# A change to a kernel

A Trainium2 kernel in raw Bass. Each change is traced through the code before it is run; then its result is given, and at the end why.

## The inputs

The reference program's inputs, by name, type and shape:

~~~text
L0_attn_u: float32 [2, 2048, 128]
L0_attn_in_proj_w: float32 [642, 128]
L0_attn_conv_w: float32 [384, 4]
L0_attn_conv_b: float32 [384]
L0_attn_conv_w_bw: float32 [384, 4]
L0_attn_conv_b_bw: float32 [384]
L0_attn_dt_bias: float32 [2]
L0_attn_dt_bias_bw: float32 [2]
L0_attn_A_log: float32 [2]
L0_attn_A_b_log: float32 [2]
L0_attn_D: float32 [2]
L0_attn_D_b: float32 [2]
L0_attn_norm_w: float32 [256]
L0_attn_out_proj_w: float32 [128, 256]
L0_ffn_gate_w: float32 [8, 128]
L0_ffn_gate_b: float32 [8]
L0_ffn_expert_bias: float32 [8]
L0_ffn_w1: float32 [8, 128, 512]
L0_ffn_b1: float32 [8, 512]
L0_ffn_w2: float32 [8, 512, 128]
L0_ffn_b2: float32 [8, 128]
L0_c: float32 [2, 128]
L0_wmod: float32 [128, 768]
~~~

## The kernel

This version passes the check below. Parts that the changes do not touch are left out, as marked.

~~~python
from contextlib import ExitStack
import numpy as np
import concourse.bass as bass
from concourse import mybir
F32 = mybir.dt.float32
BF16 = mybir.dt.bfloat16
ALU = mybir.AluOpType
ACT = mybir.ActivationFunctionType
AX_X = mybir.AxisListType.X
P = 128
B, L, DM = 2, 2048, 128
NH, HD, NS = 2, 128, 64
# ... lines 13 to 17 left out
TPB = L // P
BT = 4
BLK = BT * P
NBLK = TPB // BT
NG = 3
STEPS = 2 * NBLK
CHUNKS = STEPS * BT
# ... lines 25 to 38 left out
NSTEP = B * STEPS
NCH = B * CHUNKS
# ... lines 41 to 43 left out
LAST = NSTEP - 1
# ... lines 45 to 48 left out
def chunk_of(Q):
    b, q = divmod(Q, CHUNKS)
# ... lines 51 to 60 left out
def out_at(S, lag):
    b, s = divmod(S - lag, STEPS)
    if S < lag:
        return None
    if s > NBLK:
        return NBLK * b + s - NBLK - 1
    return NBLK * b - 1 if s == 0 and b >= 1 else None
# ... lines 68 to 70 left out
NORM_AT = {(2, 2): 0, (3, 0): 1, (3, 2): 2, (4, 0): 3}
# ... lines 72 to 74 left out
def side_order():
# ... lines 76 to 87 left out
    yield ("erow", 0)
    for S in range(NSTEP):
        A, A1, g, g1, g2 = proj_at(S), gate_at(S), out_at(S, 0), out_at(S, 1), out_at(S, 2)
        b, s = divmod(S, STEPS)
        nxt = b + 1 if b + 1 < B else None
        for j in range(BT):
            if S == LAST:
                for key in ((("lg", g2),), (("yT", g, 0), ("yT", g, 1), ("rk", g2)), (("o", g), ("h2", g1)),
# ... lines 96 to 101 left out
            if g2 is not None and j == 0:
                yield ("lg", g2)
# ... lines 104 to 108 left out
            if A1 is not None and j == 2:
                yield ("z", A1, 0)
            if g2 is not None and j == 2:
                yield ("rk", g2)
            if g is not None and j == 3:
                yield ("o", g)
            if A1 is not None and j == 3:
                yield ("z", A1, 1)
            if g1 is not None and j == 3:
                yield ("h2", g1)
            if nxt is not None:
                if (s, j) in STEPSIZE_AT:
# ... lines 121 to 129 stand in the diff
                ("rk", last)):
        yield key
USE = {}
for _key in side_order():
    USE[_key] = len(USE)
LATE = 1000
for _bank, _key in enumerate((("yT", B * NBLK - 1, 1), ("o", B * NBLK - 1, 0), ("o", B * NBLK - 1, 1))):
    USE[_key] = LATE + _bank
def build(nc, u, w_xbc, w_zdt, conv_w, conv_b, dt_bias, a_log, d_skip, norm_w, w_out, gate_w, gate_b,
          w1, w2, b2, c_t, wmod, out):
    ctx = ExitStack()
    with ctx:
# ... lines 142 to 145 left out
        bank = [ctx.enter_context(nc.psum_tensor(f"bank{i}", [P, 512], F32)) for i in range(8)]
        NQ = 2 * NH * TPB
        W = NH * TPB
# ... lines 149 to 163 left out
        row = sb("row", [P, B, 4, DM])
# ... lines 165 to 208 left out
        e0rep = sb("e0rep", [P, 2, 3, W])
        er = sb("er", [3 * W, 2 * P])
        esplit = sb("esplit", [3 * W, 2, 2 * P], BF16)
        eparts = sb("eparts", [3 * W, B, 2, P], BF16)
# ... lines 213 to 283 left out
        s_eparts = sem("s_eparts")
# ... lines 285 to 300 left out
        s_ys = sem("s_ys")
# ... lines 302 to 305 left out
        s_yz = sem("s_yz")
# ... lines 307 to 385 left out
        def side(u):
            return bank[u - LATE] if u >= LATE else bank[6 + u % 2]
        def full(u):
            return s_lfull[u - LATE] if u >= LATE else s_full[u % 2]
        def free(u):
            return s_lfree[u - LATE] if u >= LATE else s_free[u % 2]
# ... lines 392 to 397 left out
        def wait_full(eng, u):
            eng.wait_ge(full(u), 1 if u >= LATE else u // 2 + 1)
        def wait_free(eng, u):
            eng.wait_ge(free(u), 1 if u >= LATE else u // 2 + 1)
# ... lines 402 to 415 left out
        def _(sp_):
# ... lines 417 to 437 left out
            sp_.wait_ge(s_tap, HALO * NH * NSTEP)
            sp_.wait_ge(s_tapb, HALO * NSTEP)
            sp_.dma_start(w2s[:, :, :, :], w2).then_inc(s_wf, 16)
            sp_.wait_ge(s_yz, NCH)
# ... lines 442 to 473 left out
        def _(pool):
# ... lines 475 to 510 left out
            for c in range(3):
                pv = pick[c * W:(c + 1) * W, :, :].rearrange("k t (h n) -> k t h n", h=NH)
# ... lines 513 to 553 left out
            def decay_rows(Q):
                b, d, t = chunk_of(Q)
                if Q % CHUNKS == 0:
# ... lines 557 to 564 left out
            def norms(b, d, t0, t1, squares):
                hold(pool, s_sq, squares)
# ... lines 567 to 571 left out
            def forward_norms(g, j0=0, j1=BT):
                b, i = divmod(g, NBLK)
                norms(b, 0, BT * i + j0, BT * i + j1, CHUNKS * b + TPB + BT * i + j1)
            def table_constants():
                hold(pool, s_tap, HALO * NH * NSTEP)
                hold(pool, s_tapb, HALO * NSTEP)
# ... lines 578 to 592 left out
            def second_norm(g):
# ... lines 594 to 600 left out
                pool.tensor_tensor(rows[:, r:r + BT, 0:DM], rows[:, r:r + BT, 0:DM],
                                   row[:, b, 2, :].unsqueeze(1).broadcast_to([P, BT, DM]), ALU.mult).then_inc(s_h2a, 1)
            def shift(g):
                b, r = g // NBLK, (g % RB) * BT
                hold(pool, s_h2a, g + 1)
                pool.tensor_tensor(rows[:, r:r + BT, 0:DM], rows[:, r:r + BT, 0:DM],
                                   row[:, b, 1, :].unsqueeze(1).broadcast_to([P, BT, DM]), ALU.add).then_inc(s_h2, 1)
# ... lines 608 to 615 left out
            def scatter(g):
                hold(pool, s_h2, g + 1)
                if g == LASTG:
                    wait_free(pool, USE["o", g, 0])
                    wait_free(pool, USE["o", g, 1])
                else:
                    wait_free(pool, USE["o", g])
                hold_dma(pool, s_pos, g + 1)
                for j in range(BT):
                    k = (g % RB) * BT + j
                    pool.indirect_dma_start(routed[:, :], bass.IndirectOffsetOnAxis(ap=rowat[:, k, :].bitcast(mybir.dt.uint32), axis=0),
                                            rows[:, k, :], None).then_inc(s_scat[g % RB], 16)
            def cut_b2():
                hold(pool, s_b2in, 16)
                pool.memset(b2one[:, :], 0.0).then_inc(s_b2, 1)
                pool.tensor_copy(b2p[:, :, :], b2r[:, :, :]).then_inc(s_b2, 1)
                hold(pool, s_b2, 2)
                pool.tensor_tensor(b2r[:, :, :], b2r[:, :, :], b2p[:, :, :], ALU.subtract).then_inc(s_b2, 1)
                hold(pool, s_b2, 3)
                pool.tensor_copy(b2p[32:64, :, :], b2r[32:64, :, :]).then_inc(s_b2, 1)
                pool.tensor_copy(b2p[64:96, :, :], b2r[64:96, :, :]).then_inc(s_b2, 1)
                hold(pool, s_b2, 5)
                pool.tensor_tensor(b2r[64:96, :, :], b2r[64:96, :, :], b2p[64:96, :, :], ALU.subtract).then_inc(s_b2, 1)
                hold(pool, s_b2, 6)
                pool.tensor_copy(b2p[64:96, :, :], b2r[64:96, :, :]).then_inc(s_b2, 1)
                for k in range(3):
                    pool.memset(b2one[32 * k:32 * k + 1, :], 1.0).then_inc(s_b2, 1)
                hold(pool, s_b2, 10)
            for Q in range(LA):
                decay_rows(Q)
            raw_bc_there(1)
            taps_bc(1, 2)
            taps_bc(1, 1)
            for Q in range(NCH):
                S, j = divmod(Q, BT)
                b, s = divmod(S, STEPS)
                g, g1, g2 = out_at(S, 0), out_at(S, 1), out_at(S, 2)
                nxt = b + 1 if b + 1 < B else None
                if j == 0 and g is not None:
# ... lines 655 to 662 stand in the diff
                    reciprocal_deviation(NBLK * nxt + RSTD_AT[s, j])
                if j == 1 and g1 is not None:
                    second_deviation(g1)
                    if g1 < TAILG:
                        second_norm(g1)
                if j == 2 and g1 is not None:
                    if g1 < TAILG:
                        shift(g1)
                    numbers(g1)
                if j == 2 and S + 2 < NSTEP:
                    raw_bc_there(S + 2)
# ... lines 674 to 681 stand in the diff
                    if j == 2:
                        forward_norms(LASTG, 0, 2)
                        scatter(g2)
# ... lines 685 to 692 stand in the diff
            numbers(LASTG)
            scatter(LASTG - 1)
            scatter(LASTG)
            def token_numbers(s):
                hold(pool, s_rb[s % RR], 16 * (s // RR + 1))
                if s >= 4:
                    hold(pool, s_out[s % 4], 16 * (s // 4))
                pool.tensor_copy(tok[:, s % 4, :], rr[:, s % RR, 2 * DM:2 * DM + 1]).then_inc(s_tok, 1)
            def put(s):
                hold(pool, s_ob, s + 1)
                hold(pool, s_tok, s + 1)
                pool.indirect_dma_start(out_rows, bass.IndirectOffsetOnAxis(ap=tok[:, s % 4, :].bitcast(mybir.dt.uint32), axis=0),
# ... lines 705 to 713 left out
        def _(act):
            act.wait_ge(s_mod, 32)
            act.activation(csil[:, :], ct_in[:, :], ACT.Silu).then_inc(s_csil, 1)
            def modulate(A):
# ... lines 718 to 723 left out
                act.activation(hT[:, NBLK - 1 - i, :], side(u)[:, :], ACT.Identity, bias=modc[:, 0, b:b + 1],
                               scale=modc[:, 1, b:b + 1]).then_inc(free(u), 1)
            def keep_raw(A, g):
# ... lines 727 to 730 left out
                act.activation(raw[:, g, c0:c0 + BLK], side(u)[:, :], ACT.Copy).then_inc(free(u), 1)
            def tanh_z(A, m):
# ... lines 733 to 737 left out
                act.activation(zt[:, :], side(u)[:, :], ACT.Tanh, scale=0.5).then_inc(s_zt, 1)
            def softplus_exp(b):
                act.wait_ge(s_spe, b * 4 + 1)
                act.activation(sp[:, 2, :], sp[:, 1, :], ACT.Exp, scale=-1.0).then_inc(s_spe, 1)
            def softplus_log(b):
                act.wait_ge(s_spe, b * 4 + 3)
                act.activation(sp[:, 4, :], sp[:, 3, :], ACT.Ln).then_inc(s_spe, 1)
            def decay_tables(b):
                u = USE["pfx", b]
                wait_full(act, u)
                act.activation(etab[:, b, :, :], side(u)[:, 0:2 * NQ].rearrange("p (k c) -> p k c", k=2), ACT.Exp)
# ... lines 749 to 754 stand in the diff
                if S >= 1:
                    act.wait_ge(s_bc, S)
                act.activation(accb[:, :], raw[:, NH, at_raw(b, k):at_raw(b, k) + BLK], ACT.Identity,
                               bias=cb[:, d, NH:NG], scale=cw[:, d, NH, KC - 1:KC]).then_inc(s_tap0b, 1)
            def tap0_x(S, g):
                b, d, k = step_of(S)
                X = NH * S + g
                wait_free(act, USE["raw", NBLK * b + NBLK - 1 - k, g])
                if X >= 1:
                    act.wait_ge(s_gx, X)
                act.activation(bank[1][:, :], raw[:, g, at_raw(b, k):at_raw(b, k) + BLK], ACT.Identity,
# ... lines 766 to 771 left out
            def tanh_x(S, g):
                if S >= 2:
                    act.wait_ge(s_sk, BT * (S - 1))
                act.wait_ge(s_tap, HALO * (NH * S + g + 1))
                act.activation(cx[:, S % 2, g, :], bank[1][:, :], ACT.Tanh).then_inc(s_th, 1)
            def keep_b(S):
                act.wait_ge(s_bc, S + 1)
                if S >= 2:
                    act.wait_ge(s_sg, BT * (S - 1))
                act.activation(bb[0:NS, S % 2, :], cc[0:NS, S % 2, :], ACT.Copy).then_inc(s_bb, 1)
            def c_over_b(S):
                act.wait_ge(s_bb, S + 1)
                act.activation(cc[0:NS, S % 2, :], cc[NS:2 * NS, S % 2, :], ACT.Copy).then_inc(s_cc, 1)
            def tokens_major(Q):
                b, d, t = chunk_of(Q)
                act.wait_ge(s_tx, Q + 1)
                if Q % CHUNKS == 0:
                    act.wait_ge(s_a, b + 1)
                    wait_free(act, USE["pfx", b])
                if Q >= TM:
                    act.wait_ge(s_ys, Q - TM + 1)
                for h in range(NH):
                    act.activation(xt[:, Q % TM, h * HD:(h + 1) * HD], bank[0][:, h * HD:(h + 1) * HD], ACT.Copy,
                                   scale=dtv[:, b, col(d, h, t)])
                for h in range(NH):
                    last = act.activation(bs[:, Q % TM, h, h, :], bank[0][:, DI:DI + NS], ACT.Copy,
                                          scale=etab[:, b, 1, col(d, h, t)])
                last.then_inc(s_xt, 1)
            def decays(Q):
                act.wait_ge(s_sg, Q + 1)
                if Q >= 2:
                    act.wait_ge(s_m, Q - 1)
                act.activation(es[:, Q % 2, :, :], bank[2 + Q % 2][:, 0:DI].rearrange("p (h i) -> p h i", h=NH),
                               ACT.Exp).then_inc(s_e, 1)
# ... lines 806 to 808 left out
            def squares(Q):
                b, d, t = chunk_of(Q)
                act.wait_ge(s_yz, Q + 1)
                if Q >= 1:
                    act.wait_ge(s_sq, Q)
                act.activation(junk[:, :], gated(Q), ACT.Square, accum_out=ssq[:, b, d, t:t + 1]).then_inc(s_sq, 1)
            def forward(g, j0=0, j1=BT):
                b, i = divmod(g, NBLK)
                act.wait_ge(s_rn, b * (NBLK + 1) + i + 2 + j0 // 2)
                for j in range(j0, j1):
                    last = act.activation(yzf[:, g % 2, j, :], yzf[:, g % 2, j, :], ACT.Copy,
                                          scale=rn[:, b, 0, BT * i + j:BT * i + j + 1])
                last.then_inc(s_y1, 1)
            def out_T(g, m):
# ... lines 823 to 826 left out
                act.activation(yT[:, 2 * m:2 * m + 2, :], side(u)[:, :].rearrange("p (j c) -> p j c", j=2),
                               ACT.Copy).then_inc(free(u), 1)
            def second_T(g):
# ... lines 830 to 833 left out
                act.activation(h2c[:, :, :], side(u)[:, :].rearrange("p (j c) -> p j c", j=BT),
                               ACT.Copy).then_inc(free(u), 1)
# ... lines 836 to 850 left out
            act.wait_ge(s_pmod, 2)
            for b in range(B):
                last = act.activation(row[:, b, :, :], bank[2 + b][:, :].rearrange("p (k c) -> p k c", k=4), ACT.Copy)
            last.then_inc(s_row, 1)
            tanh_z(0, 0)
            tanh_z(0, 1)
            tanh_x(0, 0)
            softplus_exp(0)
            softplus_log(0)
            tap0_x(0, 1)
            tanh_bc(0)
# ... lines 862 to 912 stand in the diff
                    keep_raw(A, 0)
# ... lines 914 to 919 stand in the diff
                        out_T(g, 1)
                    if j == 2:
                        forward(LASTG, 0, 2)
                        second_T(g1)
                    continue
                if g is not None and j == 2:
                    out_T(g, 0)
                    out_T(g, 1)
                if A1 is not None and j == 2:
                    tanh_z(A1, 0)
                if A1 is not None and j == 3:
                    tanh_z(A1, 1)
                if g1 is not None and j == 3:
                    second_T(g1)
                if nxt is not None:
                    if (s, j) in MOD_AT:
# ... lines 936 to 944 stand in the diff
            second_T(LASTG - 1)
            second_T(LASTG)
            act.wait_ge(s_nexti, 1)
            act.wait_ge(s_fill0, NFILL0)
            pad_rows(act, ACT_PADS, s_pad_act)
            def rows_T(s):
                act.wait_ge(s_eT, s + 1)
                if s >= 2:
                    act.wait_ge(s_h1, s - 1)
                act.activation(hTs[:, s % 2, :], bank[s % 2][:, 0:P], ACT.Copy).then_inc(s_eTc, 1)
            def rectify_low(s):
# ... lines 956 to 971 left out
        def _(pe):
            def turn(A):
                u = USE["xT", A]
                take(pe, u)
                for j in range(BT):
                    pe.wait_ge(s_xn, BT * A + j + 1)
                    last = pe.transpose(side(u)[:, j * P:(j + 1) * P], xn[:, j, :], ident[:, :])
                last.then_inc(full(u), 1)
            def step_sizes(b):
# ... lines 981 to 984 left out
                for t in range(TPB):
                    last = pe.matmul(side(u)[:, NDT * t:NDT * (t + 1)], hT[:, t // BT, (t % BT) * P:(t % BT + 1) * P],
                                     wz[:, DI:ZW], start=True, stop=True)
                last.then_inc(full(u), 1)
            def some_step_sizes(b, i):
# ... lines 990 to 992 left out
                for j in range(BT):
                    last = pe.matmul(side(u)[:, NDT * j:NDT * (j + 1)], hT[:, NBLK - 1 - i, j * P:(j + 1) * P],
                                     wz[:, DI:ZW], start=True, stop=True)
                last.then_inc(full(u), 1)
            def sums(b):
# ... lines 998 to 1000 left out
                for d in range(2):
                    for k, m in enumerate((incl[:, d, :], strict[:, d, :])):
                        pe.matmul(side(u)[:, k * NQ + d * W:k * NQ + (d + 1) * W], m, av[:, b, d * W:(d + 1) * W],
                                  start=True, stop=True)
                    for h in range(NH):
                        last = pe.matmul(side(u)[h * NS:(h + 1) * NS, 2 * NQ + d * TPB:2 * NQ + (d + 1) * TPB],
                                         ones[:, 0:NS], av[:, b, d * W + h * TPB:d * W + (h + 1) * TPB],
                                         start=True, stop=True)
                last.then_inc(full(u), 1)
            def start_rows(b):
                u = USE["erow", b]
                take(pe, u)
                pe.wait_ge(s_rep, b + 1)
                for d in range(2):
                    last = pe.transpose(side(u)[0:3 * W, d * P:(d + 1) * P], e0rep[:, d].rearrange("p c k -> p (c k)"),
                                        ident[:, :])
                last.then_inc(full(u), 1)
            def project(A, g):
# ... lines 1019 to 1021 left out
                pe.matmul(side(u)[:, :], wx[:, g * P:(g + 1) * P], hT[:, NBLK - 1 - A % NBLK, :],
                          start=True, stop=True).then_inc(full(u), 1)
            def project_z(A, m):
                u = USE["z", A, m]
                take(pe, u)
                for j in range(2):
                    c0 = (2 * m + j) * P
                    last = pe.matmul(side(u)[:, j * DI:(j + 1) * DI], hT[:, NBLK - 1 - A % NBLK, c0:c0 + P], wz[:, 0:DI],
                                     start=True, stop=True)
                last.then_inc(full(u), 1)
            def prepare(Q):
                b, d, t = chunk_of(Q)
                S, j = divmod(Q, BT)
                c0 = (t % BT) * P
                tx, sg = bank[0], bank[2 + Q % 2]
# ... lines 1037 to 1044 stand in the diff
                    pe.transpose(tx[:, h * HD:(h + 1) * HD], cx[:, S % 2, h, c0:c0 + P], ident[:, :])
                pe.transpose(tx[:, DI:DI + P], bb[:, S % 2, c0:c0 + P], ident[:, :]).then_inc(s_tx, 1)
                if Q >= 2:
# ... lines 1048 to 1053 stand in the diff
                pe.wait_ge(s_L, Q + 1)
                for h in range(NH):
                    last = pe.matmul(sg[:, h * P:(h + 1) * P], lseg[:, Q % LA, h, :], incl[:, d, :],
                                     start=False, stop=True, skip_group_check=True)
                last.then_inc(s_sg, 1)
                if Q >= 2:
                    pe.wait_ge(s_S, Q - 1)
                    pe.wait_ge(s_yz, Q - 1)
                for h in range(NH):
                    last = pe.matmul(bank[4 + Q % 2][:, h * HD:(h + 1) * HD], cx[:, S % 2, h, c0:c0 + P],
                                     skip[:, d * NH + h, :], start=(h == 0), stop=False, skip_group_check=True)
                last.then_inc(s_sk, 1)
            def scan(Q):
# ... lines 1067 to 1080 left out
                pe.matmul(ys[:, 0:DI], cs[:, Q % 2, :], st[:, Q % 2, :], start=False, stop=True,
                          skip_group_check=True).then_inc(s_ys, 1)
            def y_turn(g, m):
# ... lines 1084 to 1086 left out
                for j in range(2):
                    for h in range(NH):
                        last = pe.transpose(side(u)[:, j * DI + h * P:j * DI + (h + 1) * P],
                                            yzf[:, g % 2, 2 * m + j, h * P:(h + 1) * P], ident[:, :])
                last.then_inc(full(u), 1)
            def out_proj(g, m=None):
# ... lines 1093 to 1097 left out
                for j in range(BT) if m is None else (2 * m, 2 * m + 1):
                    for h in range(NH):
                        last = pe.matmul(side(u)[:, j * DM:(j + 1) * DM], yT[:, j, h * P:(h + 1) * P],
                                         won[:, g // NBLK, h, :], start=(h == 0), stop=(h == NH - 1))
                last.then_inc(full(u), 1)
            def h2_turn(g):
# ... lines 1104 to 1106 left out
                for j in range(BT):
                    last = pe.transpose(side(u)[:, j * P:(j + 1) * P], rows[:, (g % RB) * BT + j, 0:DM], ident[:, :])
                last.then_inc(full(u), 1)
            def logits(g):
# ... lines 1111 to 1113 left out
                for j in range(BT):
                    last = pe.matmul(side(u)[:, j * NE:(j + 1) * NE], h2c[:, j, :], gw[:, :], start=True, stop=True)
                last.then_inc(full(u), 1)
            def ranks(g):
# ... lines 1118 to 1122 left out
                sums_of = side(u)[:, 0:V].rearrange("p (j e) -> p j e", j=BT)
                pe.matmul(side(u)[:, 0:V], strictb[:, :], hv, start=True, stop=False, skip_group_check=True)
# ... lines 1125 to 1128 left out
                for j in range(BT):
                    last = pe.matmul(side(u)[:, V:V + NE], onesb[:, :], hot[:, g % 2, j, :], start=(j == 0),
# ... lines 1131 to 1160 left out
            for Q in range(NCH):
                S, j = divmod(Q, BT)
                b, s = divmod(S, STEPS)
                A, A1, g, g1, g2 = proj_at(S), gate_at(S), out_at(S, 0), out_at(S, 1), out_at(S, 2)
                nxt = b + 1 if b + 1 < B else None
                if Q + 1 < NCH:
                    prepare(Q + 1)
                scan(Q)
                if S == LAST:
                    if j == 0:
                        logits(g2)
                    if j == 1:
                        y_turn(g, 0)
                        y_turn(g, 1)
                        ranks(g2)
# ... lines 1176 to 1185 left out
                if g2 is not None and j == 0:
                    logits(g2)
# ... lines 1188 to 1193 left out
                    project_z(A1, 0)
                if g2 is not None and j == 2:
                    ranks(g2)
                if g is not None and j == 3:
                    out_proj(g)
                if A1 is not None and j == 3:
                    project_z(A1, 1)
                if g1 is not None and j == 3:
                    h2_turn(g1)
                if nxt is not None:
                    if (s, j) in STEPSIZE_AT:
# ... lines 1205 to 1213 stand in the diff
            y_turn(LASTG, 1)
            out_proj(LASTG, 1)
            h2_turn(LASTG - 1)
            logits(LASTG - 1)
            ranks(LASTG - 1)
            h2_turn(LASTG)
            logits(LASTG)
            ranks(LASTG)
            pe.wait_ge(s_yz, NCH)
            for key in (("o", LASTG, 0), ("o", LASTG, 1), ("h2", LASTG), ("lg", LASTG), ("rk", LASTG)):
                wait_free(pe, USE[key])
# ... lines 1225 to 1271 left out
        def _(dve):
# ... lines 1273 to 1303 left out
            def normed(A):
                b, i = divmod(A, NBLK)
                k = NBLK - 1 - i
                dve.wait_ge(s_rstd, A + 1)
                dve.wait_ge(s_mv, A + 1)
                if A >= 1:
                    wait_full(dve, USE["xT", A - 1])
                for j in range(BT):
                    dve.tensor_scalar(xn[:, j, :], xs[:, b * TPB + k * BT + j, :], mv[:, j, 0:1], rstd[:, j:j + 1],
                                      ALU.subtract, ALU.mult).then_inc(s_xn, 1)
            def gate_z(A, m):
# ... lines 1315 to 1319 left out
                dve.scalar_tensor_tensor(out=zs[:, t0:t0 + 2, :].rearrange("p t c -> p (t c)"), in0=zt[:, :],
                                         scalar=1.0, in1=side(u)[:, :], op0=ALU.add,
                                         op1=ALU.mult).then_inc(free(u), 1)
# ... lines 1323 to 1328 left out
            def softplus_arg(b):
                u = USE["dt", b]
                wait_full(dve, u)
                dt_cols = side(u)[:, 0:NDT * TPB].rearrange("p (t h) -> p h t", h=NH)
                for d in range(2):
                    last = dve.tensor_tensor(sp[:, 0, d * W:(d + 1) * W].rearrange("p (h t) -> p h t", h=NH),
                                             dt_cols, biasb[:, d * NH:(d + 1) * NH, :], ALU.add)
                last.then_inc(free(u), 1)
                wait_free(dve, u)
                softplus_size(b)
            def some_softplus_arg(b, i):
# ... lines 1340 to 1342 left out
                dt_cols = side(u)[:, 0:NDT * BT].rearrange("p (t h) -> p h t", h=NH)
                for d in range(2):
                    last = dve.tensor_tensor(sp[:, 0, d * W:(d + 1) * W].rearrange("p (h t) -> p h t", h=NH)[:, :, t0:t0 + BT],
                                             dt_cols, biasb[:, d * NH:(d + 1) * NH, t0:t0 + BT], ALU.add)
                last.then_inc(free(u), 1)
# ... lines 1348 to 1352 left out
            def softplus_one(b):
                dve.wait_ge(s_spe, b * 4 + 2)
                dve.tensor_scalar(sp[:, 3, :], sp[:, 2, :], 1.0, None, ALU.add).then_inc(s_spe, 1)
# ... lines 1356 to 1366 left out
                link(dve.tensor_tensor(dtv[:, b, :], sp[:, 4, :], sp[:, 0, :], ALU.add))
                dve.tensor_tensor(av[:, b, :], dtv[:, b, :], ab[:, :, :].rearrange("p k t -> p (k t)"),
                                  ALU.mult).then_inc(s_a, 1)
            def decay_copies(b):
                wait_free(dve, USE["pfx", b])
                for c in range(3):
                    last = dve.tensor_copy(e0rep[:, :, c, :], etab[:, b, 0, :].rearrange("p (d k) -> p d k", d=2))
                last.then_inc(s_rep, 1)
            nsp = [0]
            def split(ins):
                nsp[0] += 1
# ... lines 1378 to 1389 stand in the diff
                dve.tensor_copy(ep[W:2 * W, :], esplit[W:2 * W, 1, :])
                split(dve.tensor_tensor(er[:, :], er[:, :], esplit[:, 1, :], ALU.subtract))
                dve.tensor_copy(ep[2 * W:3 * W, :], er[2 * W:3 * W, :]).then_inc(s_eparts, 1)
            def tap_x(S, g, k):
                b, d, blk = step_of(S)
                X = NH * S + g
                c0 = at_raw(b, blk) + (k - HALO) * (1 - 2 * d)
                if k == HALO - 1:
                    dve.wait_ge(s_tap0, X + 1)
                else:
                    dve.wait_ge(s_tap, HALO * X + HALO - 1 - k)
# ... lines 1401 to 1416 left out
            def mix(Q):
# ... lines 1418 to 1421 left out
                if Q >= 2:
                    dve.wait_ge(s_ys, Q - 1)
# ... lines 1424 to 1429 left out
            def carry(Q):
                b, d, t = chunk_of(Q)
                dve.wait_ge(s_ys, Q + 1)
# ... lines 1433 to 1439 left out
            def gate_y(Q):
                b, d, t = chunk_of(Q)
                S, j = divmod(Q, BT)
                if d == 1 and b >= 1 and j == 0 and S % STEPS == 1:
                    dve.wait_ge(s_ysum, 2 * NBLK * b)
                if d == 0 and j == 0:
                    g = NBLK * b + S % STEPS - NBLK
                    if g >= 2:
                        wait_free(dve, USE["yT", g - 2, 0])
                        wait_free(dve, USE["yT", g - 2, 1])
                if d == 1 and j == 0:
                    A = NBLK * b + S % STEPS
                    wait_free(dve, USE["z", A, 0])
                    wait_free(dve, USE["z", A, 1])
                dst = yzb[:, at_yzb(b, t), :] if d else yzf[:, S % 2, t % BT, :]
                dve.tensor_tensor(dst, bank[4 + Q % 2][:, 0:DI], zs[:, at_zs(b, t), :], ALU.mult).then_inc(s_yz, 1)
            def both(g, j0=0, j1=BT):
                b, i = divmod(g, NBLK)
                dve.wait_ge(s_y1, g + 1 + j0 // 2)
                for j in range(j0, j1):
                    t = BT * i + j
                    last = dve.scalar_tensor_tensor(out=yzf[:, g % 2, j, :], in0=yzb[:, at_yzb(b, t), :],
                                                    scalar=rn[:, b, 1, t:t + 1], in1=yzf[:, g % 2, j, :],
                                                    op0=ALU.mult, op1=ALU.add)
                    if j % 2 == 1:
                        last.then_inc(s_ysum, 1)
            def residual(g, m=None):
                a, r = g % 2, (g % RB) * BT
# ... lines 1468 to 1472 left out
                dve.tensor_tensor(rows[:, r + j0:r + j1, DM:2 * DM],
                                  side(u)[:, j0 * DM:j1 * DM].rearrange("p (j c) -> p j c", c=DM),
                                  xs[:, BT * g + j0:BT * g + j1, :], ALU.add).then_inc(free(u), 1)
# ... lines 1476 to 1487 left out
            def second_norm(g):
# ... lines 1489 to 1496 left out
                dve.tensor_tensor(rows[:, r:r + BT, 0:DM], rows[:, r:r + BT, 0:DM],
                                  row[:, b, 2, :].unsqueeze(1).broadcast_to([P, BT, DM]), ALU.mult).then_inc(s_h2a, 1)
                dve.wait_ge(s_h2a, g + 1)
                dve.tensor_tensor(rows[:, r:r + BT, 0:DM], rows[:, r:r + BT, 0:DM],
                                  row[:, b, 1, :].unsqueeze(1).broadcast_to([P, BT, DM]), ALU.add).then_inc(s_h2, 1)
# ... lines 1502 to 1505 left out
            def choose(g):
# ... lines 1507 to 1512 left out
                dve.tensor_tensor(lg[:, :, :], side(u)[:, 0:BT * NE].rearrange("p (j e) -> p j e", j=BT),
                                  gb_sum[:, :].unsqueeze(1).broadcast_to(wide), ALU.add).then_inc(free(u), 1)
# ... lines 1515 to 1523 left out
            def place(g):
# ... lines 1525 to 1529 left out
                rank = side(u)[:, 0:V].rearrange("p (j e) -> p j e", j=BT)
                step(g, dve.tensor_tensor(nextrow[:, 1 - a, :], side(u)[:, V:V + NE], nextrow[:, a, :], ALU.add), 5)
                dve.tensor_tensor(pos[:, :, :], rank, nextrow[:, a, :].unsqueeze(1).broadcast_to([P, BT, NE]),
                                  ALU.add).then_inc(free(u), 1)
                wait_free(dve, u)
                step(g, dve.tensor_tensor(pos[:, :, :], pos[:, :, :], hot[:, a, :, :], ALU.mult), 6)
                step(g, dve.tensor_reduce(posf[:, :], pos[:, :, :], AX_X, ALU.add), 7)
                if g >= RB:
                    dve.wait_ge(s_scat[g % RB], 64 * (g // RB))
                dve.tensor_copy(rowat[:, r:r + BT, :].rearrange("p j c -> p (j c)"), posf[:, :]).then_inc(s_pos, 1)
            def gates_of_rows():
                dve.wait_ge(s_row, 1)
                dve.tensor_copy(onesb[:, :], ones[:, :])
# ... lines 1543 to 1555 stand in the diff
                for b in range(B):
                    last = dve.scalar_tensor_tensor(out=row[:, b, 0:4:3, :], in0=row[:, b, 0:4:3, :], scalar=-1.0,
                                                    in1=gtmp[:, b], op0=ALU.add, op1=ALU.mult)
                link(last)
                for b in range(B):
                    last = dve.tensor_tensor(won[:, b], won[:, b],
                                             row[:, b, 0, :].unsqueeze(1).broadcast_to([P, NH, DM]), ALU.mult)
                last.then_inc(s_gate, 1)
            stats(0)
            dve.wait_ge(s_pmod, 1)
            dve.tensor_copy(modc[:, 0, :], bank[0][:, 0:B])
            dve.tensor_scalar(modc[:, 1, :], bank[0][:, B:2 * B], 1.0, None, ALU.add).then_inc(s_modc, 1)
            normed(0)
            stats(1)
            normed(1)
# ... lines 1571 to 1574 left out
            normed(2)
# ... lines 1576 to 1579 left out
            normed(3)
# ... lines 1581 to 1590 left out
            gate_x(0, 0)
            softplus_one(0)
            softplus_end(0)
            taps_x(0, 1)
            gate_bc(0)
            gate_x(0, 1)
            decay_copies(0)
            dve.tensor_tensor(gb_sum[:, :], gbias[:, 0, :], gbias[:, 1, :], ALU.add)
            for k in range(2 * NH):
                dve.tensor_scalar(skip[:, k, :], ident[:, :], dsk[:, k:k + 1], None, ALU.mult)
            dve.memset(padrow[:, :], 0.0).then_inc(s_dve, 1)
            cnt[0] += 1
# ... lines 1603 to 1608 stand in the diff
            last.then_inc(s_scaled, 1)
            mix(0)
            def conv_a(S, j):
                if S == 0:
                    if j == 0:
                        tap_x(1, 0, 2)
                    else:
                        gate_x(*((1, 0), (1, 1), (2, 0))[j - 1])
                elif j < 2:
                    if S + 1 < NSTEP:
                        if j == 0:
                            tap_x(S + 1, 1, 2)
                        else:
                            gate_x(S + 1, 1)
                elif S + 2 < NSTEP:
                    if j == 2:
                        tap_x(S + 2, 0, 2)
                    else:
                        gate_x(S + 2, 0)
            def conv_b(S, j):
# ... lines 1629 to 1631 left out
                elif S == 0 and j in (1, 2):
                    taps_x(j, 2 - j)
                elif j == 0 and S + 1 < NSTEP:
                    tap_x(S + 1, 1, 1)
                    tap_x(S + 1, 1, 0)
                elif j == 2 and S + 2 < NSTEP:
                    tap_x(S + 2, 0, 1)
                    tap_x(S + 2, 0, 0)
                if j == 1 and S + 1 < NSTEP:
                    gate_bc(S + 1)
            for Q in range(NCH):
                S, j = divmod(Q, BT)
# ... lines 1644 to 1657 stand in the diff
                    dve.memset(rows[:, :, 2 * DM:], 0.0).then_inc(s_tail, 1)
                if S == STEPS and j == 2:
                    p0 = at_raw(1, 0)
                    dve.memset(raw[:, :, p0 - HALO:p0], 0.0).then_inc(s_halo, 1)
                if S == LAST:
                    if j == 0:
                        choose(g2)
                        both(g)
                    if j == 1:
                        place(g2)
                        second_norm(g1)
                    if j == 2:
# ... lines 1670 to 1672 left out
                        choose(g1)
                    continue
                if g2 is not None and j == 0:
                    choose(g2)
                if g is not None and j == 1:
                    both(g)
                if A1 is not None and j == 2:
                    gate_z(A1, 0)
                if g2 is not None and j == 2:
                    place(g2)
                if g is not None and j == 3:
                    residual(g)
# ... lines 1685 to 1706 stand in the diff
            residual(LASTG, 0)
            residual(LASTG, 1)
            choose(LASTG - 1)
            second_norm(LASTG)
            place(LASTG - 1)
            choose(LASTG)
            place(LASTG)
            nt = [0]
            NTAB0 = 3
            def tab(ins):
                nt[0] += 1
                ins.then_inc(s_tab, 1)
                dve.wait_ge(s_tab, NTAB0 + nt[0])
            dve.wait_ge(s_tapb, HALO * NSTEP)
# ... lines 1721 to 1739 left out
            dve.tensor_tensor(gdiff, row[:, 1, 3, :], row[:, 0, 3, :], ALU.subtract).then_inc(s_gd, 1)
# ... lines 1741 to 1750 left out
            def gates(s):
# ... lines 1752 to 1756 left out
                dve.scalar_tensor_tensor(out=gsel[:, a, :], in0=gdiff, scalar=flag[:, a, :],
                                         in1=row[:, 0, 3, :], op0=ALU.mult, op1=ALU.add).then_inc(s_gs, 1)
# ... lines 1759 to 1813 left out
~~~

## The check

Each version is built for the chip and then run in the instruction-level simulator with its race detector on. The run must end, and the outputs must be finite and agree with the reference within bounds. A version can fail by a data race, a semaphore race, a deadlock, NaN or inf, wrong values, a read of memory that it has not written, or a refusal by the build. The simulator fills memory that was never written with NaN and refuses most reads of bytes that still belong to an earlier tile.

## Change 1, to the kernel above

~~~diff
--- before.py
+++ after.py
@@ -121,9 +121,9 @@
                     yield ("dt", nxt, STEPSIZE_AT[s, j])
                 if (s, j) in TURN_AT:
                     yield ("xT", NBLK * nxt + TURN_AT[s, j])
-                if (s, j) == (6, 1):
+                if (s, j) == (6, 0):
                     yield ("pfx", nxt)
-                if (s, j) == (7, 0):
+                if (s, j) == (6, 3):
                     yield ("erow", nxt)
     last = B * NBLK - 1
     for key in (("rk", last - 2), ("h2", last - 1), ("lg", last - 1), ("rk", last - 1), ("h2", last), ("lg", last),
@@ -655,8 +655,12 @@
                     forward_norms(g)
                 if Q + LA < NCH:
                     decay_rows(Q + LA)
+                if S == 0 and j == 2:
+                    cut_b2()
                 if j == 0 and S + 1 < NSTEP:
                     taps_bc(S + 1, 0)
+                if j == 0 and out_at(S, 3) is not None and S <= LAST:
+                    scatter(out_at(S, 3))
                 if s == NBLK and j == 1:
                     norms(b, 1, 0, TPB, CHUNKS * b + TPB)
                 if nxt is not None and (s, j) in RSTD_AT:
@@ -674,8 +678,6 @@
                     taps_bc(S + 2, 2)
                 if j == 3 and S + 2 < NSTEP:
                     taps_bc(S + 2, 1)
-                if j == 3 and g2 is not None and S < LAST:
-                    scatter(g2)
                 if S == LAST:
                     if j == 0:
                         table_constants()
@@ -685,8 +687,6 @@
                     if j == 3:
                         second_deviation(g)
                         numbers(g)
-                if S == 1 and j == 2:
-                    cut_b2()
             forward_norms(LASTG, 2, BT)
             scatter(LASTG - 2)
             second_deviation(LASTG)
@@ -749,6 +749,10 @@
                 act.activation(etot[:, b, :, :],
                                side(u)[:, 2 * NQ:2 * NQ + 2 * TPB].rearrange("p (d t) -> p d t", d=2),
                                ACT.Exp).then_inc(free(u), 1)
+            def start_rows_out(b):
+                u = USE["erow", b]
+                wait_full(act, u)
+                act.activation(er[:, :], side(u)[0:3 * W, 0:2 * P], ACT.Copy).then_inc(free(u), 1)
             def tap0_bc(S):
                 b, d, k = step_of(S)
                 wait_free(act, USE["raw", NBLK * b + NBLK - 1 - k, 2])
@@ -862,51 +866,66 @@
             tanh_x(0, 1)
             decay_tables(0)
             keep_b(0)
+            start_rows_out(0)
             c_over_b(0)
             tap0_bc(1)
             tap0_x(1, 0)
             tokens_major(0)
             decays(0)
             def conv_first(S, j):
+                if j == 3:
+                    squares(BT * S + 3)
                 if S == 0 and j == 1:
                     tanh_x(1, 0)
+                    squares(0)
                     tanh_bc(1)
                     tap0_x(1, 1)
                 elif S == 0 and j == 2:
                     tanh_x(1, 1)
-                    keep_b(1)
                     tap0_bc(2)
                     c_over_b(1)
                     tap0_x(2, 0)
                 elif j == 1:
                     if S + 1 < NSTEP:
                         tanh_x(S + 1, 1)
+                    squares(BT * S)
+                    if S + 1 < NSTEP:
                         tanh_bc(S + 1)
                     if S + 2 < NSTEP:
                         tap0_x(S + 2, 0)
                 elif j == 2:
                     if S + 1 < NSTEP:
-                        keep_b(S + 1)
+                        c_over_b(S + 1)
                     if S + 2 < NSTEP:
                         tap0_bc(S + 2)
-                    if S + 1 < NSTEP:
-                        c_over_b(S + 1)
                 elif j == 3 and S + 2 < NSTEP:
-                    tanh_x(S + 2, 0)
                     tap0_x(S + 2, 1)
             for Q in range(NCH):
                 S, j = divmod(Q, BT)
                 b, s = divmod(S, STEPS)
                 A, A1, g, g1 = proj_at(S), gate_at(S), out_at(S, 0), out_at(S, 1)
                 nxt = b + 1 if b + 1 < B else None
-                if Q >= 1:
+                if S == LAST and j == 2 or j == 3:
                     squares(Q - 1)
-                if Q + 1 < NCH:
+                if j == 3 and S + 2 < NSTEP:
+                    tokens_major(Q + 1)
+                    tanh_x(S + 2, 0)
+                    decays(Q + 1)
+                elif j % 2 == 1 and Q + 1 < NCH:
                     tokens_major(Q + 1)
                     decays(Q + 1)
+                elif j % 2 == 0:
+                    decays(Q + 1)
+                    if j == 2 and S + 1 < NSTEP:
+                        keep_b(S + 1)
+                    tokens_major(Q + 1)
                 conv_first(S, j)
-                if nxt is not None and (s, j) == (6, 2):
+                if nxt is not None and (s, j) == (5, 3):
+                    softplus_log(nxt)
+                if nxt is not None and (s, j) == (6, 1):
                     decay_tables(nxt)
+                if nxt is not None and (s, j) == (7, 0):
+                    start_rows_out(nxt)
                 if g is not None and j == 0:
                     forward(g)
                 if A is not None and j == 0:
@@ -914,6 +933,8 @@
                     keep_raw(A, 1)
                 if A is not None and j == 1:
                     keep_raw(A, 2)
+                if j == 1 and S < LAST:
+                    squares(Q)
                 if S == LAST:
                     if j == 1:
                         out_T(g, 0)
@@ -936,9 +957,6 @@
                         modulate(NBLK * nxt + MOD_AT[s, j])
                     if (s, j) == (5, 1):
                         softplus_exp(nxt)
-                    if (s, j) == (5, 3):
-                        softplus_log(nxt)
-            squares(NCH - 1)
             out_T(LASTG, 0)
             forward(LASTG, 2, BT)
             out_T(LASTG, 1)
@@ -1037,8 +1055,6 @@
                 if j == 0:
                     pe.wait_ge(s_gx, NH * (S + 1))
                     pe.wait_ge(s_cc, S + 1)
-                if Q % CHUNKS == 0:
-                    pe.wait_ge(s_eparts, b + 1)
                 if Q >= 1:
                     pe.wait_ge(s_xt, Q)
                 for h in range(NH):
@@ -1048,6 +1064,8 @@
                     pe.wait_ge(s_m, Q - 1)
                 pe.matmul(sg[:, DI:DI + P], bb[:, S % 2, c0:c0 + P], cc[:, S % 2, c0:c0 + P],
                           start=True, stop=True)
+                if Q % CHUNKS == 0:
+                    pe.wait_ge(s_eparts, b + 1)
                 pe.matmul(sg[:, DI + P:DI + 2 * P], pick[:, t, :], eparts[:, b, d, :], start=True, stop=True)
                 pe.matmul(sg[:, 0:DI], identb[:, :], negm[:, d, :, :].rearrange("p h i -> p (h i)"),
                           start=True, stop=False, skip_group_check=True)
@@ -1205,9 +1223,9 @@
                         some_step_sizes(nxt, STEPSIZE_AT[s, j])
                     if (s, j) in TURN_AT:
                         turn(NBLK * nxt + TURN_AT[s, j])
-                    if (s, j) == (6, 1):
+                    if (s, j) == (6, 0):
                         sums(nxt)
-                    if (s, j) == (7, 0):
+                    if (s, j) == (6, 3):
                         start_rows(nxt)
             ranks(LASTG - 2)
             out_proj(LASTG, 0)
@@ -1378,12 +1396,10 @@
                 ins.then_inc(s_split, 1)
                 dve.wait_ge(s_split, nsp[0])
             def cut_starts(b):
-                u = USE["erow", b]
-                wait_full(dve, u)
-                dve.tensor_copy(er[:, :], side(u)[0:3 * W, 0:2 * P]).then_inc(free(u), 1)
-                wait_free(dve, u)
+                wait_free(dve, USE["erow", b])
                 split(dve.tensor_copy(esplit[:, 0, :], er[:, :]))
                 split(dve.tensor_tensor(er[:, :], er[:, :], esplit[:, 0, :], ALU.subtract))
+            def cut_rest(b):
                 split(dve.tensor_copy(esplit[:, 1, :], er[:, :]))
                 ep = eparts[:, b].rearrange("p d c -> p (d c)")
                 dve.tensor_copy(ep[0:W, :], esplit[0:W, 0, :])
@@ -1543,13 +1559,13 @@
                 dve.tensor_copy(strictb[:, :], strict[:, 1, :])
                 for b in range(B):
                     dve.tensor_scalar(row[:, b, 2, :], row[:, b, 2, :], 1.0, None, ALU.add)
-                g2 = row[:, :, 0:4:3, :]
                 link(dve.tensor_scalar(gtmp[:, 0], row[:, 0, 0:4:3, :], -1.0, None, ALU.mult))
                 link(dve.tensor_scalar(gtmp[:, 1], row[:, 1, 0:4:3, :], -1.0, None, ALU.mult))
                 for b in range(B):
                     last = dve.tensor_tensor(gtmp[:, b], gtmp[:, b], row[:, b, 0:4:3, :], ALU.max)
                 link(last)
                 link(dve.tensor_scalar(gtmp[:, :, :, :], gtmp[:, :, :, :], 0.25, None, ALU.max))
+            def signs_of_rows():
                 for b in range(B):
                     last = dve.tensor_scalar(row[:, b, 0:4:3, :], row[:, b, 0:4:3, :], 0.0, 2.0, ALU.is_ge, ALU.mult)
                 link(last)
@@ -1603,6 +1619,7 @@
             dve.wait_ge(s_dve, cnt[0])
             fill0(dve.memset(padrow[:, 2 * DM:2 * DM + 1], float(NTOK)))
             cut_starts(0)
+            cut_rest(0)
             for h in range(NH):
                 for b in range(B):
                     last = dve.tensor_scalar(won[:, b, h, :], wo[:, h, :], nw[:, h:h + 1], 0.5, ALU.mult, ALU.mult)
@@ -1644,14 +1661,27 @@
                 b, s = divmod(S, STEPS)
                 A1, g, g1, g2 = gate_at(S), out_at(S, 0), out_at(S, 1), out_at(S, 2)
                 nxt = b + 1 if b + 1 < B else None
+                if nxt is not None and (s, j) in NORM_AT:
+                    normed(NBLK * nxt + NORM_AT[s, j])
+                if nxt is not None and (s, j) == (5, 2):
+                    softplus_one(nxt)
+                gate_y(Q)
+                if j == 3:
+                    conv_a(S, j)
                 if Q + 1 < NCH:
                     mix(Q + 1)
-                conv_a(S, j)
+                if j < 3:
+                    conv_a(S, j)
                 carry(Q)
-                gate_y(Q)
+                if nxt is not None and (s, j) == (7, 0):
+                    cut_starts(nxt)
+                if nxt is not None and (s, j) == (7, 1):
+                    cut_rest(nxt)
                 conv_b(S, j)
-                if S == 4 and j == 1:
+                if S == 1 and j == 1:
                     gates_of_rows()
+                if S == 1 and j == 3:
+                    signs_of_rows()
                 if S == 4 and j == 3:
                     dve.wait_ge(s_b2, 10)
                     dve.wait_ge(s_gate, 1)
@@ -1685,22 +1715,16 @@
                 if A1 is not None and j == 3:
                     gate_z(A1, 1)
                 if nxt is not None:
-                    if (s, j) in NORM_AT:
-                        normed(NBLK * nxt + NORM_AT[s, j])
                     if (s, j) in STAT_AT:
                         stats(NBLK * nxt + STAT_AT[s, j])
                     if (s, j) in ARG_AT:
                         some_softplus_arg(nxt, ARG_AT[s, j])
                     if (s, j) == (5, 0):
                         softplus_size(nxt)
-                    if (s, j) == (5, 2):
-                        softplus_one(nxt)
-                    if (s, j) == (6, 0):
+                    if (s, j) == (5, 3):
                         softplus_end(nxt)
-                    if (s, j) == (6, 3):
+                    if (s, j) == (6, 2):
                         decay_copies(nxt)
-                    if (s, j) == (7, 1):
-                        cut_starts(nxt)
             place(LASTG - 2)
             both(LASTG, 2, BT)
             second_norm(LASTG - 1)
~~~

### Trace

1. The hunks in order.
 - `side_order`: "pfx" moves to (6,0), "erow" to (6,3).
 - Pool: `cut_b2` moves to S=0, j=2. `scatter` moves from g2 at j=3 to `out_at(S, 3)` at j=0.
 - ACT: new `start_rows_out` copies the erow side bank into `er`. `conv_first`, `squares`, `decays`, `tokens_major`, `keep_b` and `softplus_log` are reordered, and `decay_tables` moves to (6,1).
 - PE: the `s_eparts` wait moves down to just before the `pick` matmul. `sums` moves to (6,0), `start_rows` to (6,3).
 - DVE: `cut_starts` loses its PSUM copy and is split into `cut_starts` and `cut_rest`. `gates_of_rows` is split, with `signs_of_rows` at S=1, j=3.
 - DVE loop: `normed`, `softplus_one` and `gate_y(Q)` go ahead of `mix(Q+1)`. `conv_a` runs before `mix` only at j=3. `softplus_end` moves to (5,3), `decay_copies` to (6,2).

2. Do the side-bank uses still match PE order? `USE` numbers "pfx" at (6,0) and "erow" at (6,3), and PE calls `sums(nxt)` and `start_rows(nxt)` at those same places. The chain in steps of s,j is: `softplus_size` (5,0), `softplus_exp` (5,1), `softplus_one` (5,2), `softplus_log` and `softplus_end` (5,3), `sums` (6,0), `decay_tables` (6,1), `decay_copies` (6,2), `start_rows` (6,3), `start_rows_out` and `cut_starts` (7,0), `cut_rest` (7,1). Each consumer is at or after its producer, so the order agrees.

3. Who writes `er` under the new name? ACT: `act.activation(er[:, :], side(u)[0:3 * W, 0:2 * P], ACT.Copy).then_inc(free(u), 1)`, after `wait_full(act, u)`. ACT may read PSUM and write SBUF. DVE then runs `wait_free(dve, USE["erow", b])` before reading `er`. For b=1 the overwrite follows `start_rows(1)`, which waits on `s_rep` 2. That increment comes from `decay_copies(1)`, well behind the `cut_rest(0)` reads on DVE. `split` waits order most of those reads. The last `er` read increments `s_eparts`, and `prepare(0)` on PE waits for it before `start_rows(1)`, so the chain closes.

4. Do `squares` calls keep index order, since each waits `s_sq >= Q`? For S=0: at j=1 `squares(0)`, then `squares(1)` at the end of the iteration. At j=3 come `squares(2)` and, in `conv_first`, `squares(3)`. A middle S=5 gives 20, 21, 22, 23. At S=LAST: j=1 gives 4S; `squares(Q)` is skipped by `S < LAST`; j=2 gives 4S+1; j=3 gives 4S+2 and 4S+3. Every Q occurs once, in order, so removing the trailing `squares(NCH - 1)` is balanced.

5. Can ACT hang on `decays(Q+1)` placed before `tokens_major(Q+1)`? `prepare(Q+1)` on PE waits `s_xt >= Q+1`, which is chunk Q's token copy, before its transposes. It does not wait for chunk Q+1's copy before `s_sg`. ACT issued chunk Q's copy one iteration earlier, so no cycle appears.

6. Are all scatters still issued? With TPB=16, BT=4, NBLK=4, STEPS=8, B=2: LAST=15 and LASTG is 7. `out_at(S,3)` gives g=0,1,2 at S=8,9,10 and g=3 at S=11. Group 4 is the `g2` scatter at S=15, j=2, and groups 5, 6 and 7 come after the loop. At S=15 `out_at(15,3)` has s=4, not greater than 4, so it is None. All eight groups occur once.

7. `prepare` runs the `sg[:, DI:DI + P]` matmul before the `s_eparts` wait, but that matmul reads only `bb` and `cc`. The `pick` matmul that reads `eparts` stands after the wait. This closes.

8. Which wait covers the PSUM read in `gate_y(Q)`? Its whole body is printed. Its conditional waits are `s_ysum`, free of ("yT", ...) and free of ("z", ...). The read is `bank[4 + Q % 2][:, 0:DI]`, with nothing on `s_ys`. The writer is PE: `prepare` starts the accumulation there with the `skip` matmul (`s_sk`), and `scan(Q)` ends it with `pe.matmul(ys[:, 0:DI], cs[:, Q % 2, :], st[:, Q % 2, :], ...).then_inc(s_ys, 1)`. The count `s_ys` = Q+1 therefore means that chunk Q's sum is complete.

9. In the old order `mix(Q+1)`, `conv_a`, `carry(Q)`, `gate_y(Q)`, the line `dve.wait_ge(s_ys, Q + 1)` in `carry(Q)` stood ahead of the read on the same queue. In the new order the loop calls `gate_y(Q)` first and `carry(Q)` later, so this wait no longer protects the read.

10. Could another earlier DVE wait imply it? First trip, Q=0: the queue has `mix(0)`, then `gate_y(0)`. `mix(0)` skips its `s_ys` wait (`if Q >= 2`), `normed` is not called at (0,0), and d=0 with j=0 gives g=-4, so the yT wait is skipped. No printed wait asks for `s_ys` >= 1. `scan(0)` uses the `cs` that `mix(0)` is named to feed, so it can finish only after `mix(0)`, at the moment DVE goes on to `gate_y(0)`. Middle trip, Q=9: `carry(8)` left `s_ys` >= 9 known and `mix(9)` asks for 8; chunk 9 needs 10. Last trip, Q=63: known 63, needed 64. The gap holds on every trip with no intervening call that waits for chunk Q's scan.

11. What follows? DVE reads a bank while PE accumulates into the same bank and quadrants, unordered. The Trainium skill's PSUM page says a TensorE write against a VectorE read of one bank and quadrant at once raises a collision, and that PSUM should be guarded by semaphore. The overview page adds that engines synchronise only through semaphores. Values could also be partial sums, but the unordered access is detected before any output is compared.

12. Remaining places: `signs_of_rows` at S=1, j=3 stays ahead of the `s_gate` wait at S=4, j=3. The removed local `g2` in `gates_of_rows` has no printed use left. `cut_b2` waits on `s_b2in`, whose DMA line is left out.

13. Weighing: the side-bank, `er`, squares and scatter moves close. The hoisted `gate_y(Q)` has lost the `s_ys` wait in `carry(Q)` and is unordered with `scan(Q)` from Q=0. The forecast is a data race on the bank 4/5 accumulator, ahead of any wrong-value comparison.

Verdict before the run: it fails with a data race (chance of passing: 4 in 100).

### Result

The version failed with a data race.

~~~text
PsumBankConflict: PSUM bank conflict (core 0): DVE READ(bank4) and the earlier PE WRITE(bank4) both use PSUM bank 4, partitions 0-31, and nothing orders them: the earlier instruction is PE instruction #78 and engine DVE is only synchronized with PE instructions through #64.
Prior Instruction I-4201 :  PE Matmult out=[dt.float32@bank4_set+384:[[512, 128], [1, 128]]] in=[dt.float32@xt_set+128:[[512, 128], [1, 128]], dt.float32@bs_set+128:[[512, 128], [1, 128]]] start_tensor_calc=False stop_tensor_calc=False tile_size=(128, 128) tile_position=(0, 0) 
Current Instruction I-8670 : DVE TensorTensor wait:S[s_free0]>=7 out=[dt.float32@yzb_set+3840:[[5120, 128], [1, 256]]] in=[dt.float32@bank4_set:[[512, 128], [1, 256]], dt.float32@zs_set+3840:[[5120, 128], [1, 256]]] op=AluOpType.mult  update:S[s_yz]++1
~~~

## Trying a fix

Steps 8 to 10 found this: the DVE TensorTensor reading `bank4_set` is `gate_y(0)`, PE #78 is an accumulating matmul of `scan(0)`, and DVE knows PE only through #64. A repair must supply `s_ys` >= Q + 1 inside `gate_y`, keeping the new call order.

~~~diff
--- before.py
+++ after.py
@@ -1468,4 +1468,5 @@
                     wait_free(dve, USE["z", A, 0])
                     wait_free(dve, USE["z", A, 1])
+                dve.wait_ge(s_ys, Q + 1)
                 dst = yzb[:, at_yzb(b, t), :] if d else yzf[:, S % 2, t % BT, :]
                 dve.tensor_tensor(dst, bank[4 + Q % 2][:, 0:DI], zs[:, at_zs(b, t), :], ALU.mult).then_inc(s_yz, 1)
~~~

The last matmul of `scan(Q)` increments `s_ys`, so the read follows the whole sum. The new risk is a deadlock, as DVE now waits before `mix(Q + 1)`. PE runs `prepare(Q + 1)` first, but its printed waits ask only for `s_m`, `s_S` and `s_yz` >= Q, which earlier trips supply. A left-out wait or a second fault hidden behind the race, likely in a moved ACT or Pool call, remains possible. Chance of passing: 83 in 100.

The patched version passed the check.

The run confirms that no order fault or deadlock shows in the simulator; the patched version was not run on a chip. The wait cures the fault, but `mix(Q + 1)` now stands behind `scan(Q)` on DVE, so that overlap goes. Placing #78 in `scan(0)` rests on left-out lines. The forecast's "ask only for `s_m`, `s_S` and `s_yz` >= Q" is false: `prepare(Q + 1)` also waits for `s_xt` and `s_L`, at block starts for `s_gx` and `s_cc`, and at the first chunk of each `b` for `s_eparts`.

## Why change 1 failed

In the passing kernel `carry(Q)` ran before `gate_y(Q)`, so its `dve.wait_ge(s_ys, Q + 1)` covered the read on the same queue.

The rule is in the message and in the Trainium skill's PSUM page: a TensorE write and a VectorE read of one bank and quadrant at once raise an error, even at disjoint columns. On a chip, overlap would end in that error, and an early read could also take an unfinished sum (not run).

The trace in hindsight. The forecast was right. Steps 8 and 9 decided it and hold.

Step 10 is false where it says "d=0 with j=0 gives g=-4, so the yT wait is skipped". At Q=0, d is 1: the message shows the output in `yzb`, and `norms(b, 1, 0, TPB, CHUNKS * b + TPB)` counts the d=1 chunks first. The z waits run instead, and they do not cover `scan(0)`.

In step 10 the link from `mix(0)` to `cs` was read from names, since those lines are left out. Step 12 left `cut_b2` open, and the pass of the patched version settles it for the simulator.

To carry over. When a consumer is moved ahead of another call on the same engine, list the waits inside the call it overtakes and check whether any read or write of the consumer relied on one of them.
